# A change to a kernel

A Trainium2 kernel in Tile. Each change is traced through the code before it is run; then its result is given, and at the end why.

## The reference

~~~python
import numpy as np
import jax
import jax.numpy as jnp
def _softmax(x, axis=-1):
    return jax.nn.softmax(x, axis=axis)
def _gelu(x):
    return jax.nn.gelu(x, approximate=True)
def _silu(x):
    return jax.nn.silu(x)
def _sigmoid(x):
    return jax.nn.sigmoid(x)
def _layernorm(x, axis=-1, eps=1e-05):
    m = jnp.mean(x, axis=axis, keepdims=True)
    v = jnp.var(x, axis=axis, keepdims=True)
    return (x - m) / jnp.sqrt(v + eps)
def _scatter_add(tgt, idx, src, axis=0):
    return tgt.at[idx].add(src)
def _segment_sum(src, seg, n):
    return jax.ops.segment_sum(src, seg, n)
kernel_name = 'mk_gnn_preln_d1_gnn_r8_c1a144'
def setup_inputs(seed: int=0):
    np.random.seed(seed)
    _w = jnp.asarray
    def _rec_inputs():
        import jax
        import jax.numpy as jnp
        _gk = jax.random.key(seed)
        x = -0.0005121 + 1.001 * jax.random.normal(jax.random.fold_in(_gk, 1), (12500, 64), jnp.float32)
        _s = jax.random.randint(jax.random.fold_in(_gk, 2), (200000,), 0, 12500, jnp.int32)
        _d = jax.random.randint(jax.random.fold_in(_gk, 3), (200000,), 0, 12500, jnp.int32)
        _loop = jnp.arange(12500, dtype=jnp.int32)
        src = jnp.concatenate([_s, _d, _loop])
        dst = jnp.concatenate([_d, _s, _loop])
        _o = jnp.argsort(dst, stable=True)
        src = src[_o]
        dst = dst[_o]
        edge_attr_32 = -9.77346e-05 + 0.999888 * jax.random.normal(jax.random.fold_in(_gk, 12), (412500, 32), jnp.float32)
        return (x, src, dst, edge_attr_32)
    x, src, dst, edge_attr_32 = _rec_inputs()
    def _L0_gnn_setup():
        import jax, jax.numpy as jnp
        import numpy as np
        N_NODES = 6250
        N_EDGES = 200000
        NODE_DIM = 64
        EDGE_DIM = 32
        UNITS = 64
        def _glorot(key, shape):
            fan_in, fan_out = (shape[0], shape[1])
            lim = jnp.sqrt(6.0 / (fan_in + fan_out))
            return jax.random.uniform(key, shape, jnp.float32, -lim, lim)
        key = jax.random.key(seed)
        ks = jax.random.split(key, 16)
        msg_in = 2 * NODE_DIM + EDGE_DIM
        upd_in = NODE_DIM + UNITS
        return {'node_features': jax.random.normal(ks[0], (N_NODES, NODE_DIM), jnp.float32), 'edge_features': jax.random.normal(ks[1], (N_EDGES, EDGE_DIM), jnp.float32), 'senders': jax.random.randint(ks[2], (N_EDGES,), 0, N_NODES, jnp.int32), 'receivers': jnp.sort(jax.random.randint(ks[3], (N_EDGES,), 0, N_NODES, jnp.int32)), 'W1': _glorot(ks[4], (msg_in, UNITS)), 'b1': jnp.zeros((UNITS,), jnp.float32), 'W2': _glorot(ks[5], (UNITS, UNITS)), 'b2': jnp.zeros((UNITS,), jnp.float32), 'Wa1': _glorot(ks[6], (msg_in, UNITS)), 'ba1': jnp.zeros((UNITS,), jnp.float32), 'Wa2': _glorot(ks[7], (UNITS, 1)), 'ba2': jnp.zeros((1,), jnp.float32), 'Wu1': _glorot(ks[8], (upd_in, UNITS)), 'bu1': jnp.zeros((UNITS,), jnp.float32), 'Wu2': _glorot(ks[9], (UNITS, UNITS)), 'bu2': jnp.zeros((UNITS,), jnp.float32)}
    _L0_gnn_all = _L0_gnn_setup()
    _L0_gnn_in = {k: v for k, v in _L0_gnn_all.items() if k in ('W1', 'b1', 'W2', 'b2', 'Wa1', 'ba1', 'Wa2', 'ba2', 'Wu1', 'bu1', 'Wu2', 'bu2')}
    del _L0_gnn_all
    return {'x': x, 'src': src, 'dst': dst, 'edge_attr_32': edge_attr_32, 'L0_gnn_W1': _L0_gnn_in['W1'], 'L0_gnn_b1': _L0_gnn_in['b1'], 'L0_gnn_W2': _L0_gnn_in['W2'], 'L0_gnn_b2': _L0_gnn_in['b2'], 'L0_gnn_Wa1': _L0_gnn_in['Wa1'], 'L0_gnn_ba1': _L0_gnn_in['ba1'], 'L0_gnn_Wa2': _L0_gnn_in['Wa2'], 'L0_gnn_ba2': _L0_gnn_in['ba2'], 'L0_gnn_Wu1': _L0_gnn_in['Wu1'], 'L0_gnn_bu1': _L0_gnn_in['bu1'], 'L0_gnn_Wu2': _L0_gnn_in['Wu2'], 'L0_gnn_bu2': _L0_gnn_in['bu2']}
def reference(x, src, dst, edge_attr_32, L0_gnn_W1, L0_gnn_b1, L0_gnn_W2, L0_gnn_b2, L0_gnn_Wa1, L0_gnn_ba1, L0_gnn_Wa2, L0_gnn_ba2, L0_gnn_Wu1, L0_gnn_bu1, L0_gnn_Wu2, L0_gnn_bu2):
    import jax
    import jax.numpy as jnp
    def _L0_gnn_ref(node_features, edge_features, senders, receivers, W1, b1, W2, b2, Wa1, ba1, Wa2, ba2, Wu1, bu1, Wu2, bu2):
        import jax, jax.numpy as jnp
        import numpy as np
        N_NODES = 6250
        N_EDGES = 200000
        NODE_DIM = 64
        EDGE_DIM = 32
        UNITS = 64
        def _glorot(key, shape):
            fan_in, fan_out = (shape[0], shape[1])
            lim = jnp.sqrt(6.0 / (fan_in + fan_out))
            return jax.random.uniform(key, shape, jnp.float32, -lim, lim)
        act = jax.nn.swish
        msg_in = jnp.concatenate([node_features[senders], node_features[receivers], edge_features], axis=-1)
        messages = act(msg_in @ W1 + b1) @ W2 + b2
        att_logits = act(msg_in @ Wa1 + ba1) @ Wa2 + ba2
        att = jax.nn.softmax(att_logits, axis=0)
        messages = messages * att
        aggregated = jax.ops.segment_sum(messages, receivers, num_segments=node_features.shape[0])
        upd_in = jnp.concatenate([node_features, aggregated], axis=-1)
        return act(upd_in @ Wu1 + bu1) @ Wu2 + bu2
    h = jnp.maximum(_layernorm(x, axis=-1), 0.0)
    x = x + _L0_gnn_ref(h, edge_attr_32, src, dst, L0_gnn_W1, L0_gnn_b1, L0_gnn_W2, L0_gnn_b2, L0_gnn_Wa1, L0_gnn_ba1, L0_gnn_Wa2, L0_gnn_ba2, L0_gnn_Wu1, L0_gnn_bu1, L0_gnn_Wu2, L0_gnn_bu2)
    return x
~~~

## The kernel

This version passes the check below. Parts that the changes do not touch are left out, as marked.

~~~python
from contextlib import ExitStack
import concourse.bass as bass
import concourse.tile as tile
from concourse import bass_isa, mybir
from concourse._compat import with_exitstack
from concourse.masks import make_identity
F32 = mybir.dt.float32
I32 = mybir.dt.int32
AF = mybir.ActivationFunctionType
ALU = mybir.AluOpType
AX = mybir.AxisListType
ENG = mybir.EngineType
PSUM = bass.MemoryType.PSUM
DRAM = bass.MemoryType.DRAM
P = 128
EP = 128
D = 64
DE = 32
U = 64
C = 2 * U
S1 = U + 1
K = 8
G = 16
R = 32
SHIFT = 8
W = R + SHIFT
WR = 64
H = K // 2
E2 = H * EP
B = 4
NQ = 4
NC = 8
TABLES = 4
EVERY = 3
PHASE = 1
SLOTS = (((0, 24), (24, 24)), ((48, 24), (72, 12)), ((84, 24), (108, 20)))
ROUND = 12582912.0
WIDE = 128
EPS = 1e-5
NEG = -3.0e38
BIG = 3.0e38
PARTS = [("pair", 4 * C), ("we", C), ("bias", C), ("wu2h", 2 * D), ("wa2", U), ("bu2", D), ("w_bu", U),
         ("w2b", U), ("wu1a", U), ("wu2", D), ("ba2", 1), ("w_bup", 2 * U), ("bu1", 1)]
HALVED = 4
WHY = "a receiver's number; windows past the last node are padded"
@with_exitstack
def gnn_kernel(ctx: ExitStack, tc: tile.TileContext, n_edges, x, src, src_row, dst, dst_row, first, edge,
               weights, out):
    nc = tc.nc
    NB = x.shape[0] // P
    T = src.shape[1]
    NG = T // K
    NP = NB * P
    CB = 14 if NB % 14 == 0 else 2
    full = n_edges // EP
    const = ctx.enter_context(tc.tile_pool(name="const", bufs=1))
    dram = ctx.enter_context(tc.tile_pool(name="dram", bufs=1, space=DRAM))
    ts_d = dram.tile([NP, C], F32, name="ts_d")
    tr_d = dram.tile([NP + WR, C], F32, name="tr_d")
    hT_d = dram.tile([2 * D, NB // 2, P], F32, name="hT_d")
    bu_d = dram.tile([U, NB, P], F32, name="bu_d")
    NT = -(-NB // NC)
    bq_d = dram.tile([NT, P, P // 2 * NC], F32, name="bq_d")
    xb_d = dram.tile([NT, P, NC * D], F32, name="xb_d")
    ident = const.tile([P, P], F32, name="ident")
    make_identity(nc, ident)
    w_all = const.tile([P, sum(n for _, n in PARTS)], F32, name="w_all")
    part, at = {}, 0
    for name, n in PARTS:
        part[name] = w_all[:, at:at + n]
        at += n
    nh = sum(n for _, n in PARTS[:HALVED])
    w_pair = part["pair"].rearrange("p (r n) -> p r n", r=2)
# ... lines 74 to 79 left out
    src_full = const.tile([P, T], I32, name="src_sb")
    src_sb = src_full[:EP]
    base_sb = const.tile([1, NG + 1], I32, name="base_sb")
    iota_w = const.tile([P, 2, W], F32, name="iota_w")
    nc.gpsimd.iota(iota_w, pattern=[[-SHIFT, 2], [1, W]], base=0, channel_multiplier=0,
                   allow_small_or_imprecise_dtypes=True)
    iota_p = const.tile([P, 1], F32, name="iota_p")
# ... lines 87 to 89 left out
    real = const.tile([EP, K], F32, name="real")
# ... lines 91 to 93 left out
    unreal = const.tile([EP, K], F32, name="unreal")
    nc.vector.tensor_scalar(unreal, real, 1.0, BIG, op0=ALU.subtract, op1=ALU.mult)
    zero = const.tile([P, P], F32, name="zero")
    nc.vector.memset(zero, 0.0)
    dloc = const.tile([EP, T], F32, name="dloc")
    bj = const.tile([P, NG, 2], F32, name="bj")
    hT = const.tile([2 * D, NB // 2, P], F32, name="hT")
    far = const.tile([EP, 3], F32, name="far")
    wrong = const.tile([EP, 1], I32, name="wrong")
    gather = ctx.enter_context(tc.tile_pool(name="gather", bufs=7))
    with tc.tile_pool(name="node1", bufs=1) as node1, \
            tc.tile_pool(name="node", bufs=2) as node, \
            tc.tile_pool(name="node_ps", bufs=2, space=PSUM) as node_ps:
        x_v = x.rearrange("(p b) d -> p b d", b=NB)
        sizes = [8] + [min(CB, NB - 16 - c) for c in range(0, NB - 16, CB)] + [8] if NB > 16 else [NB]
        chunks = [(sum(sizes[:i]), n) for i, n in enumerate(sizes)]
        xcs = []
        for c, n in chunks:
            xc = node.tile([P, CB, D], F32, name="xc", bufs=min(len(chunks), 8))[:, :n, :]
            nc.sync.dma_start(xc, x_v[:, c:c + n, :])
            xcs.append(xc)
            if c == chunks[min(1, len(chunks) - 1)][0]:
                nc.sync.dma_start(w_all[:, :nh], weights[:, :nh])
                nc.sync.dma_start(w_all[:, nh:], weights[:, nh:])
        nc.sync.dma_start(src_full, src)
        nc.sync.dma_start(base_sb[:, :NG], first)
        dst_full = node1.tile([P, T], I32, name="dst_sb")
        nc.sync.dma_start(dst_full, dst)
        dst_sb = dst_full[:EP]
        base_full = node1.tile([P, NG], I32, name="base_p")
        base_p = base_full[:EP]
        nc.sync.dma_start(base_full, bass.AP(tensor=first.tensor, offset=first.offset,
                                             ap=[[0, P], [1, NG]]))
        pin = tc.keep_in_program_order
        def windows():
            pin(nc.vector.tensor_tensor(dloc.rearrange("p (g k) -> p g k", k=K),
                                        dst_sb.rearrange("p (g k) -> p g k", k=K),
                                        base_p[:, :, None].to_broadcast([EP, NG, K]), ALU.subtract))
            last4 = dloc.rearrange("p (g k) -> p g k", k=K)[:, :, H:]
            pin(nc.vector.tensor_scalar(last4, last4, -float(SHIFT), None, op0=ALU.add))
            pin(nc.vector.tensor_tensor(dloc[:, T - K:], dloc[:, T - K:], real, ALU.mult))
            for h in range(2):
                pin(nc.vector.tensor_scalar(bj[:, :, h], base_full, iota_p, float(SHIFT * h),
                                            op0=ALU.add, op1=ALU.add))
            fall = node1.tile([EP, NG - 1], F32, name="fall")
            pin(nc.vector.tensor_tensor(fall, base_p[:, :NG - 1], base_p[:, 1:], ALU.subtract))
            pin(nc.vector.tensor_reduce(far[:, 2:3], fall, AX.X, ALU.max))
        eps = node1.tile([P, 1], F32, name="eps")
        nc.vector.memset(eps, EPS)
        pin(nc.scalar.activation(node1.tile([P, 1], F32, name="spare"), eps, AF.Sqrt))
        xms, sqs, rstds, hs, tss = ({} for _ in range(5))
        def squares(i):
            subtract(i)
            square(i)
        def subtract(i):
            n = chunks[i][1]
            total = node.tile([P, CB], F32, name="total")[:, :n]
            pin(nc.vector.tensor_reduce(total, xcs[i], AX.X, ALU.add))
            xm = xms[i] = node.tile([P, CB, D], F32, name="xm", bufs=3)[:, :n, :]
            pin(nc.vector.scalar_tensor_tensor(xm, total[:, :, None].to_broadcast([P, n, D]), -1.0 / D,
                                               xcs[i], op0=ALU.mult, op1=ALU.add))
        def square(i):
            n = chunks[i][1]
            sq = sqs[i] = node.tile([P, CB, D], F32, name="sq", bufs=3)[:, :n, :]
            pin(nc.scalar.activation(sq, xms[i], AF.Square))
        def totals(i):
            n = chunks[i][1]
            rstd = rstds[i] = node.tile([P, CB], F32, name="rstd")[:, :n]
            pin(nc.vector.tensor_reduce(rstd, sqs.pop(i), AX.X, ALU.add))
        def deviation(i):
            pin(nc.scalar.activation(rstds[i], rstds[i], AF.Sqrt, bias=eps, scale=1.0 / D))
        def normal(i):
            n = chunks[i][1]
            rstd = rstds.pop(i)
            pin(nc.vector.reciprocal(rstd, rstd))
            h = hs[i] = node.tile([P, CB, D], F32, name="h")[:, :n, :]
            pin(nc.vector.scalar_tensor_tensor(h, xms.pop(i), 0.0,
                                               rstd[:, :, None].to_broadcast([P, n, D]),
                                               op0=ALU.max, op1=ALU.mult))
        def transpose(i):
            c, nn = chunks[i]
            h = hs.pop(i)
            pts = []
            for b in range(0, nn, 8):
                n = min(8, nn - b)
                pt = node_ps.tile([P, 4, P], F32, name="pt")
                for k in range(n // 2):
                    pin(nc.tensor.transpose(pt[:, k, :], h[:, b + 2 * k:b + 2 * k + 2, :], ident))
                q = (c + b) // 2
                pin(nc.scalar.copy(hT[:, q:q + n // 2, :], pt[:, :n // 2, :]))
        def senders(i, first, last):
            c, nn = chunks[i]
            last = min(last, nn)
            if first == 0:
                tss[i] = node.tile([P, CB, C], F32, name="ts")[:, :nn, :]
            ts = tss[i]
            for b in range(first, last, 4):
                m = min(4, last - b)
                pn = node_ps.tile([P, 4, C], F32, name="pn", bufs=4)
# ... lines 193 to 222 left out
        for c, nn in chunks:
            tr = node.tile([P, CB, C], F32, name="tr")[:, :nn, :]
            for b in range(0, nn, 4):
                n = min(4, nn - b)
                pn = node_ps.tile([P, 4, C], F32, name="pn", bufs=4)
# ... lines 228 to 240 left out
def node_bias(tc, b, v, work, ps):
    nc = tc.nc
    NB, w_bu = v["NB"], v["w_bu"]
    n = min(4, NB - b)
    hb = work.tile([D + 1, 4, P], F32, name="hb")
    nc.vector.memset(hb[D:, :, :], 1.0)
    for r in range(2):
        nc.sync.dma_start(hb[:D, r:n:2, :], v["hT_d"][r * D:(r + 1) * D, b // 2:(b + n) // 2, :])
    pb = ps.tile([P, 4, P], F32, name="mt")
    nc.tensor.matmul(pb[:U, :n, :], w_bu, hb[:, :n, :], start=True, stop=True)
    return pb[:U, :n, :]
def tile_bias(tc, c, first, v, work, ps, bus):
    nc = tc.nc
    pin = tc.keep_in_program_order
    m = min(NC, v["NB"] - c)
    if first:
        bus[c] = work.tile([U, P * NC], F32, name="bu", bufs=1)[:, :P * m]
    elif m <= 4:
        return
    i = 0 if first else 4
    n = min(4, m - i)
    pb = ps.tile([P, 4, P], F32, name="mt")[:, :n // 2, :]
    pin(nc.tensor.matmul(pb, v["w_bup"], v["hT"][:, (c + i) // 2:(c + i + n) // 2, :], start=True, stop=True))
    to = bus[c].rearrange("u (h k p b) -> u k h p b", h=2, k=2, b=m // 2)
    for b in range(i, i + n):
        r, k = b % 2, b // (m // 2)
        if b >= i + 2 and m // 2 > 1:
            continue
        q = 2 if m // 2 > 1 else 1
        rows = slice(r * U, (r + 1) * U)
        at = b - k * (m // 2)
        pin(nc.vector.tensor_scalar(
            to[:, k, :, :, at:at + 2 * q - 1:2],
            pb[rows, (b - i) // 2:(b - i) // 2 + q, :].rearrange("u q (h p) -> u h p q", h=2),
            v["bu1"][rows], None, op0=ALU.add))
def tile_bias_out(tc, c, v, bus):
    m = min(NC, v["NB"] - c)
    for h in range(2):
        tc.nc.sync.dma_start(v["bq_d"][c // NC, h * U:(h + 1) * U, :P // 2 * m],
                             bus[c][:, h * P // 2 * m:(h + 1) * P // 2 * m])
def halves(ap, c, n, k, NB):
    return ap.rearrange("(h p b) d -> p h b d", h=2, b=NB)[:, :, c + k * n // 2:c + (k + 1) * n // 2, :]
def tile_rest(tc, c, step, v, work, rest):
    nc = tc.nc
    n = min(NC, v["NB"] - c)
    if step == 0:
        xt = rest[c] = work.tile([P, 4 * P], F32, name="xt", bufs=1)[:, :n * D]
# ... lines 288 to 295 left out
    else:
        nc.sync.dma_start(v["xb_d"][c // NC, :, :n * D], rest.pop(c))
def one_pass(tc, n_edges, v):
    nc = tc.nc
    NB, T, NG, NP, NT = (v[k] for k in ("NB", "T", "NG", "NP", "NT"))
# ... lines 301 to 307 left out
    ACTS, WINS, AHEAD = 8, 3, 2
    starts = list(range(0, NG - 11, B)) + [NG - 11, NG - 9] + list(range(NG - 7, NG))
    NS = len(starts)
    batch = [sum(1 for i in starts if i <= g) - 1 for g in range(NG)]
    size = [e - i for i, e in zip(starts, starts[1:] + [NG])]
    pin = tc.keep_in_program_order
    with ExitStack() as ctx:
        keep = ctx.enter_context(tc.tile_pool(name="keep", bufs=1))
        NH = NP // 2
        sums = keep.tile([P, NH + 2 * W], F32, name="sums")
        stand = keep.tile([P, NH + 2 * W], F32, name="stand")
        bases = keep.tile([33, NG + 1], I32, name="bases")
        base_lo, base_hi = bases[0:1], bases[32:33]
        nc.vector.memset(base_lo, 0)
        nc.vector.memset(base_hi, 0)
        nc.vector.tensor_scalar(base_lo[:, :NG], base_sb[:, :NG], float(NH), float(W),
                                op0=ALU.min, op1=ALU.add)
        nc.vector.tensor_scalar(base_hi[:, :NG], base_sb[:, :NG], float(W - NH), 0.0,
                                op0=ALU.add, op1=ALU.max)
        nmax = keep.tile([P, NS + 1], F32, name="nmax")
        nc.vector.memset(nmax[:, 0:1], BIG)
        scale = keep.tile([P, NS], F32, name="scale")
        total = keep.tile([P, 1], F32, name="total")
        nc.vector.memset(total, 0.0)
        start = keep.tile([P, 2], F32, name="start")
        nc.vector.memset(start[:, 0:1], 0.0)
        nc.vector.memset(start[:, 1:2], BIG)
        ones = keep.tile([P, P], F32, name="ones")
        nc.vector.memset(ones, 1.0)
        inv = keep.tile([P, 1], F32, name="inv")
        eos = [keep.tile([P, NQ * H * P], F32, name=f"eo{i}") for i in range(2)]
        dbs = keep.tile([P, NQ * H * P], F32, name="dbs")
        hT = v["hT"].rearrange("d b p -> d (b p)")
        stack = keep.tile([2 * D, C], F32, name="stack")
        nc.vector.tensor_tensor(stack, v["w_pair"][:, 0, :C], v["w_pair"][:, 0, C:], ALU.add)
        half = keep.tile([P, 1], F32, name="half")
        nc.vector.memset(half[:D], 0.0)
        nc.vector.memset(half[D:], 1.0)
        w2u = keep.tile([S1, 2, U], F32, name="w2u")
        acts = [keep.tile([EP, K, S1], F32, name=f"acts{i}") for i in range(ACTS)]
        for a in acts:
            nc.vector.memset(a[:, :, U:S1], 1.0)
        wins = [keep.tile([P, 2, 2, C], F32, name=f"wins{i}") for i in range(WINS)]
# ... lines 351 to 355 left out
        with tc.tile_pool(name="work2", bufs=2) as work2, \
                tc.tile_pool(name="small", bufs=3) as small, \
                tc.tile_pool(name="pre_ps", bufs=AHEAD + 1, space=PSUM) as pre_ps, \
                tc.tile_pool(name="one_ps", bufs=1, space=PSUM) as one_ps:
            pes, gss, lgs, ps_, psums, sps, pps, ees, mts, nums, cols = ({} for _ in range(11))
            w2t_ps = one_ps.tile([P, 4, P], F32, name="mt")[:U, 0, :S1]
            nc.tensor.transpose(w2t_ps, w2b, ident[:S1, :S1])
            w2t = small.tile([U, S1], F32, name="w2t", bufs=1)
            nc.vector.tensor_copy(w2t, w2t_ps)
            w2u_ps = one_ps.tile([P, 4, P], F32, name="mt")[:S1, 0, :U]
            nc.tensor.matmul(w2u_ps, w2t, wu1a, start=True, stop=True)
            for h in range(2):
                nc.vector.tensor_copy(w2u[:, h, :], w2u_ps)
            chosen = {g for g in range(8, NG - 12) if g % EVERY == PHASE}
            def numbers(g):
                if g in chosen:
                    e = (g * K + K - 1) * EP
                    n = nums[g] = small.tile([P, EP], I32, name="num", bufs=2)
                    nc.sync.dma_start(n, bass.AP(tensor=v["src_row"].tensor,
                                                 offset=v["src_row"][:, e:].offset, ap=[[0, P], [1, EP]]))
            def places(g):
                if g not in chosen:
                    return
                n = nums[g]
                near = small.tile([1, EP], F32, name="near", bufs=1)
                to = small.tile([1, EP], I32, name="to", bufs=2)
                pin(nc.vector.tensor_scalar(to, n[0:1], 1, None, op0=ALU.logical_shift_right))
                m = NB // 2
                pin(nc.vector.tensor_scalar(near, to, 1.0 / m, 0.5 / m - 0.5, op0=ALU.mult, op1=ALU.add))
                pin(nc.vector.tensor_scalar(near, near, ROUND, None, op0=ALU.add))
                pin(nc.vector.tensor_scalar(near, near, ROUND, float(1 - m * P), op0=ALU.subtract, op1=ALU.mult))
                pin(nc.vector.scalar_tensor_tensor(to, to, float(P), near, op0=ALU.mult, op1=ALU.add))
                pin(nc.vector.tensor_scalar(n, n, 1, None, op0=ALU.bitwise_and))
                cols[g] = small.tile([P, EP], F32, name="cols", bufs=2), to
            def columns(g, first, n):
                if g not in chosen:
                    return
                to, at = cols[g]
                _, regs = nc.values_load_multi_w_load_instructions(
                    at[0:1, first:first + n], engines=[ENG.Activation], min_val=0, max_val=NP // 2 - 1,
                    skip_runtime_bounds_check_because=WHY)
                for i in range(n):
                    pin(nc.scalar.copy(to[:, first + i:first + i + 1], hT[:, bass.ds(regs[i], 1)]))
            def burst(g, k):
                for i in range(EVERY):
                    columns(g + 3 + i, *SLOTS[EVERY - 1 - i][k])
            at_sp, at_lo, at_hi, bus, rest = {}, {}, {}, {}, {}
            tr_w = bass.AP(tensor=tr_d.tensor, offset=tr_d.offset,
                           ap=[[C, NP + WR - SHIFT], [SHIFT * C, 2], [1, C]])
            def registers(g, engine, at, base=base_sb, top=NP - 1):
                n = min(NQ, NG + (base is not base_sb) - g)
                _, regs = nc.values_load_multi_w_load_instructions(
                    base[0:1, g:g + n], engines=[engine], min_val=0, max_val=top,
                    skip_runtime_bounds_check_because=WHY)
                for i in range(n):
                    at[g + i] = regs[i]
            def load(g):
                t = g * K
                if g % NQ == 0:
                    registers(g, ENG.SP, at_sp)
                full = gather.tile([P, K, C], F32, name="gs")
                gs = gss[g] = full[:EP]
                for j in range(K - (g in chosen)):
                    rows = WIDE if j in (2, 3) else EP
                    nc.gpsimd.indirect_dma_start(
                        out=full[:rows, j, :], out_offset=None, in_=ts_d[:, :],
                        in_offset=bass.IndirectOffsetOnAxis(ap=src_full[:rows, t + j:t + j + 1], axis=0))
                if g % NQ == 0:
                    n = min(NQ, NG - g) * E2
                    eo = eos[g // NQ % 2]
                    i = g // NQ % 2
                    db = dbs[i * WR:(i + 1) * WR].bitcast(I32)
                    for i in range(g, min(g + NQ, NG)):
                        e = slice((i - g) * E2, (i - g + 1) * E2)
                        ees[i] = eo[:, e], db[:, e]
                    nc.sync.dma_start(eo[WR:, :n],
                                      edge[:, g * E2:g * E2 + n])
                    for r in range(2):
                        nc.sync.dma_start(
                            db[r * R:(r + 1) * R, :n],
                            bass.AP(tensor=dst_row.tensor, offset=dst_row[r:r + 1, g * E2:].offset,
                                    ap=[[0, R], [1, n]]))
                eo, db = ees.pop(g)
                win = wins[g % WINS]
                for r in range(2):
                    nc.sync.dma_start(win[r * R:(r + 1) * R, :, r, :],
                                      tr_w[bass.ds(at_sp[g], R), :, :])
                for h in range(2):
                    e = slice(h * E2 // 2, (h + 1) * E2 // 2)
                    pin(nc.vector.tensor_scalar(eo[:WR, e], db[:, e], bj[g // NQ % 2 * WR:(g // NQ % 2 + 1) * WR, g, h:h + 1], None,
                                                op0=ALU.is_equal))
                pe = pes[g] = pre_ps.tile([P, K, C], F32, name="pe")[:EP]
                for q in range(H):
                    pin(nc.tensor.matmul(pe[:, 2 * q:2 * q + 2, :], eo[:, q * EP:(q + 1) * EP],
                                         win[:, q // 2, :, :], start=True,
                                         stop=q < H - 1 or g not in chosen))
                if g in chosen:
                    to, _ = cols[g]
                    pin(nc.vector.scalar_tensor_tensor(to, nums[g], half, to, op0=ALU.is_equal, op1=ALU.mult))
                    pin(nc.tensor.matmul(pe[:, K - 1, :], to, stack, start=False, stop=True))
            def begin(g):
                n = K - (g in chosen)
                pin(nc.vector.tensor_tensor(gss[g][:, :n, :], pes[g][:, :n, :], gss[g][:, :n, :], ALU.add))
                if n < K:
                    pin(nc.vector.tensor_copy(gss[g][:, n, :], pes[g][:, n, :]))
                pin(nc.scalar.activation(pes[g], gss[g], AF.Tanh))
            def end(g, then=None):
                s = batch[g]
                if g == starts[s]:
                    lgs[s] = small.tile([EP, B * K], F32, name="lg")
                gs, th = gss.pop(g), pes.pop(g)
                def message():
                    pin(nc.vector.scalar_tensor_tensor(acts[g % ACTS][:, :, 0:U], th[:, :, U:C], 1.0,
                                                       gs[:, :, U:C], op0=ALU.add, op1=ALU.mult))
                if g < NG - 1:
                    message()
                att = th[:, :, 0:U]
                pin(nc.vector.scalar_tensor_tensor(att, th[:, :, 0:U], 1.0, gs[:, :, 0:U],
                                                   op0=ALU.add, op1=ALU.mult))
                pin(nc.vector.tensor_tensor(att, att, wa2[:EP, None, :].to_broadcast([EP, K, U]),
                                            ALU.mult))
                k = (g - starts[s]) * K
                pin(nc.vector.tensor_reduce(lgs[s][:, k:k + K], att, AX.X, ALU.add))
# ... lines 479 to 484 left out
            def top(s):
                n = size[s] * K
                lg = lgs[s]
                pin(nc.vector.tensor_tensor(lg[:, :n], lg[:, :n], ba2_c[:EP].to_broadcast([EP, n]), ALU.add))
                if s == NS - 1:
                    pin(nc.vector.tensor_tensor(lg[:, n - K:n], lg[:, n - K:n], real, ALU.mult))
                    pin(nc.vector.tensor_tensor(lg[:, n - K:n], lg[:, n - K:n], unreal, ALU.add))
                mx = small.tile([EP, 1], F32, name="mx")
                pin(nc.vector.tensor_reduce(mx, lg[:, :n], AX.X, ALU.max))
                mt = one_ps.tile([P, 4, P], F32, name="mt")[:, 0, :EP]
                pin(nc.tensor.transpose(mt, mx.to_broadcast([EP, P]), ident[:EP, :EP]))
                return mt
            def weigh(s):
                n = size[s] * K
                gm = small.tile([P, 1], F32, name="gm")
                pin(nc.vector.tensor_reduce(gm, mts.pop(s), AX.X, ALU.max, negate=True))
                pin(nc.vector.tensor_tensor(nmax[:, s + 1:s + 2], gm, nmax[:, s:s + 1], ALU.min))
                fall = small.tile([P, 1], F32, name="fall")
                pin(nc.vector.tensor_tensor(fall, nmax[:, s + 1:s + 2], nmax[:, s:s + 1], ALU.subtract))
                pin(nc.scalar.activation(scale[:, s:s + 1], fall, AF.Exp))
                p = ps_[s] = small.tile([EP, B * K], F32, name="p")
                psum = small.tile([EP, 1], F32, name="psum")
                pin(nc.scalar.activation(p[:, :n], lgs.pop(s)[:, :n], AF.Exp, bias=nmax[:EP, s + 1:s + 2],
                                         accum_out=psum))
                psums[s] = psum
            def by_node(g):
                k = (g - starts[batch[g]]) * K
                wt = work2.tile([EP, K, W], F32, name="wt")
                p = ps_[batch[g]]
                for j in range(K):
                    pin(nc.vector.tensor_scalar(wt[:, j, :], iota_w[:EP, j // H, :],
                                                dloc[:, g * K + j:g * K + j + 1],
                                                p[:, k + j:k + j + 1],
                                                op0=ALU.is_equal, op1=ALU.mult))
                sp = sps[g] = one_ps.tile([P, 4, P], F32, name="sp")[:S1, 0, :W]
                for j in range(K):
                    pin(nc.tensor.matmul(sp, acts[g % ACTS][:, j, :], wt[:, j, :],
                                         start=j == 0, stop=j == K - 1))
            def out_of(g):
                sp = sps[g]
                ss = sps[g] = work2.tile([S1, W], F32, name="ss")
                pin(nc.scalar.copy(ss, sp))
            def project(g):
                pp = pps[g] = one_ps.tile([P, 4, P], F32, name="mt")[:, 0, :W]
                pin(nc.tensor.matmul(pp, w2u.rearrange("s h u -> s (h u)"), sps.pop(g),
                                     start=True, stop=True))
            def put(g, part=None):
# ... lines 532 to 535 left out
                for h, at in enumerate((at_lo, at_hi)):
                    rows, cols = slice(h * U, (h + 1) * U), bass.ds(at[g], W)
                    if part != "stand":
                        pp = pps[g]
                        if g == starts[s]:
                            pin(nc.vector.scalar_tensor_tensor(sums[rows, cols], sums[rows, cols],
                                                               scale[rows, s:s + 1], pp[rows],
                                                               op0=ALU.mult, op1=ALU.add))
                        else:
                            pin(nc.vector.tensor_tensor(sums[rows, cols], sums[rows, cols], pp[rows],
                                                        ALU.add))
                    if part != "sums":
                        pin(nc.vector.tensor_copy(stand[rows, cols],
                                                  nmax[rows, s + 1:s + 2].to_broadcast([U, W])))
            assert NB % 2 == 0 and NT <= 13
            bs, xs, spare = {}, {}, {}
            def width(t):
                return min(NC, NB - t * NC)
            def inputs(t):
                n = P // 2 * NC
                if t < 8:
                    i = (t // 4 + (NG - 1) // NQ + 1) % 2
                    bs[t], xs[t] = eos[i][:, t % 4 * n:(t % 4 + 1) * n], hT[:, t * n:(t + 1) * n]
                else:
                    gs = gather.tile([P, K, C], F32, name="gs").rearrange("p k c -> p (k c)")
                    bs[t], xs[t] = gs[:, :n], gs[:, n:]
                m = width(t)
                bs[t], xs[t] = bs[t][:, :P // 2 * m], xs[t][:, :m * D]
                nc.sync.dma_start(bs[t], bq_d[t, :, :P // 2 * m])
                nc.sync.dma_start(xs[t], xb_d[t, :, :m * D])
            at, weighed = [None, None], [0]
            def weigh_upto(s):
                while weighed[0] <= s:
                    weigh(weighed[0])
                    weighed[0] += 1
            def totals(s):
                pin(nc.vector.scalar_tensor_tensor(total[:EP], total[:EP], scale[:EP, s:s + 1], psums.pop(s),
                                                   op0=ALU.mult, op1=ALU.add))
            def sum_up(g):
                one, two = at
                if one is not None:
                    out_of(one)
                yield
                if two is not None:
                    put(two)
                yield
                if one is not None:
                    project(one)
                if g is not None:
                    s = batch[g]
                    weigh_upto(s)
                    if g == starts[s]:
                        totals(s)
                    by_node(g)
                at[:] = g, one
                yield
            for g in range(AHEAD):
                load(g)
            done = 0
            for g in range(NG):
# ... lines 596 to 604 left out
                if g < 4:
                    w = -(-(NH + 2 * W) // 4)
                    for k, table in enumerate((sums, stand)):
                        piece = table[:, g * w:min((g + 1) * w, NH + 2 * W)]
                        pin(nc.scalar.activation(
                            piece, start[:, k:k + 1].to_broadcast([P, piece.shape[1]]), AF.Copy))
                if more:
                    next(more)
                burst(g, 0)
                if g + AHEAD < NG:
                    load(g + AHEAD)
                numbers(g + 7)
                places(g + 6)
                if g >= 16 and g // 8 - 2 < NT and g % 8 in (1, 5):
                    tile_bias(tc, (g // 8 - 2) * NC, g % 8 == 1, v, work2, one_ps, bus)
                if more:
                    next(more)
                if g == NG - 1:
                    break
# ... lines 624 to 635 left out
                if 20 <= g < 27:
                    n = NB // 2 // 7
                    cut = slice((g - 20) * n, (g - 19) * n)
                    nc.sync.dma_start(v["hT_d"][:, cut, :], v["hT"][:, cut, :])
                if g == min(30, NG):
                    pin(nc.vector.tensor_reduce(far[:, 0:1], dloc, AX.X, ALU.max))
                    pin(nc.vector.tensor_scalar(far[:, 0:1], far[:, 0:1], -float(R - 1), None,
                                                op0=ALU.add))
                if g == min(40, NG):
                    pin(nc.vector.tensor_reduce(far[:, 1:2], dloc, AX.X, ALU.min, negate=True))
                if g == min(46, NG):
                    worst = small.tile([EP, 1], F32, name="worst", bufs=1)
                    pin(nc.vector.tensor_reduce(worst, far, AX.X, ALU.max))
                    worst_ps = one_ps.tile([P, 4, P], F32, name="mt")[:EP, 0, :EP]
                    pin(nc.tensor.transpose(worst_ps, worst.to_broadcast([EP, EP]), ident[:EP, :EP]))
                if g == min(47, NG):
                    pin(nc.vector.tensor_reduce(worst, worst_ps, AX.X, ALU.max))
                    pin(nc.vector.tensor_scalar(wrong, worst, 0.0, None, op0=ALU.is_gt))
# ... lines 654 to 659 left out
            tc.mark_branch_hint_location("again", "LikelyTaken",
                                         engines=[ENG.SP, ENG.DVE, ENG.PE, ENG.Activation])
            two, one = at[1], at[0]
            end(NG - 1, then=lambda: put(two))
            out_of(one)
# ... lines 665 to 672 left out
            free = [gather.tile([P, K, C], F32, name="gs").rearrange("p k c -> p (k c)") for _ in range(2)]
            free.append(hT[:, 8 * P // 2 * NC:8 * P // 2 * NC + K * C])
            uts, outs = ([f[:, i * P // 2 * NC:(i + 1) * P // 2 * NC] for f in free] for i in range(2))
            free_ps = [pre_ps.tile([P, K, C], F32, name="pe").rearrange("p k c -> p (k c)") for _ in range(3)]
# ... lines 677 to 679 left out
            def factor(t):
                n = width(t)
                if t in (1, 2):
                    acts_ps.append(one_ps.tile([P, 4, P], F32, name=(None, "sp", "mt")[t]).rearrange("p k c -> p (k c)"))
                fac = facs[t] = acts_ps[t % 3][:, :P // 2 * n]
                pin(nc.scalar.activation(fac.rearrange("u (p b) -> u p b", b=n),
                                         fv[:, :, t * NC:t * NC + n], AF.Exp, bias=last, scale=-1.0))
            def first(t):
                n = width(t)
                fac, ut = facs.pop(t), uts[t % 3][:, :P // 2 * n]
                for k in range(2):
                    pin(nc.vector.scalar_tensor_tensor(
                        ut.rearrange("u (k p i) -> u k p i", k=2, i=n // 2)[:, k],
                        sv[:, :, t * NC + k * n // 2:t * NC + (k + 1) * n // 2], inv,
                        fac.rearrange("u (p k i) -> u k p i", k=2, i=n // 2)[:, k],
                        op0=ALU.mult, op1=ALU.mult))
                pin(nc.gpsimd.tensor_tensor(ut, ut, bs.pop(t), ALU.add))
            def silu(t):
                n = P // 2 * width(t)
                ut, th = uts[t % 3][:, :n], acts_ps[t % 3][:, :n]
                pin(nc.scalar.activation(th, ut, AF.Tanh, scale=0.5))
                pin(nc.vector.scalar_tensor_tensor(ut, th, 1.0, ut, op0=ALU.add, op1=ALU.mult))
            def second(t):
                n = width(t) // 2
                uv = uts[t % 3][:, :P * n].rearrange("u (m i) -> u i m", i=n)
                po = pos[t] = free_ps[1 + t % 2][:, :H * 2 * D].rearrange("p (i h d) -> p i h d", h=2, d=D)[:, :n]
                for i in range(n):
                    pin(nc.tensor.matmul(po[:, i, :, :], uv[:, i], wu2h, start=True, stop=True))
            def rest(t):
                n = width(t)
                res = outs[t % 3][:, :n * D]
                rv, xv = (a.rearrange("p (h i d) -> p i h d", h=2, d=D) for a in (res, xs.pop(t)))
                pin(nc.vector.tensor_tensor(rv, pos.pop(t), xv, ALU.add))
                for k in range(2):
                    nc.sync.dma_start(
                        halves(v["out"], t * NC, n, k, NB),
                        res[k * P // 2:(k + 1) * P // 2].rearrange("p (h b d) -> p h b d", h=2, d=D))
            all_ps = one_ps.tile([P, 4, P], F32, name="mt")[:, 0, :]
# ... lines 718 to 735 left out
def general(tc, n_edges, v, dst):
    nc = tc.nc
    NB, T, NG, NP, CB, full = (v[k] for k in ("NB", "T", "NG", "NP", "CB", "full"))
    ident, src_sb, ts_d, tr_d, edge, dram = (
        v[k] for k in ("ident", "src_sb", "ts_d", "tr_d", "edge", "dram"))
    wa2, ba2_c, bu2_r, w2b, wu1a, wu2, bu_d, w_edge = (
        v[k] for k in ("wa2", "ba2_c", "bu2_r", "w2b", "wu1a", "wu2", "bu_d", "we"))
    with ExitStack() as ctx:
        keep = ctx.enter_context(tc.tile_pool(name="keep_g", bufs=1))
        act_d = dram.tile([EP, T, S1], F32, name="act_d")
        sum_d = [dram.tile([NP + P, S1], F32, name=f"sum_d{r}") for r in range(TABLES)]
        before = keep.tile([EP, EP], F32, name="before")
        nc.vector.memset(before, 1.0)
        nc.gpsimd.affine_select(before, before, pattern=[[-1, EP]], compare_op=ALU.is_gt, fill=0.0,
                                base=0, channel_multiplier=1)
        spare = keep.tile([EP, 1], F32, name="spare")
        nc.gpsimd.iota(spare, pattern=[[0, 1]], base=NP, channel_multiplier=1,
                       allow_small_or_imprecise_dtypes=True)
        dst_sb = keep.tile([EP, T], I32, name="dst_g")
        nc.sync.dma_start(dst_sb, dst)
        dstf = keep.tile([EP, T], F32, name="dstf")
        nc.vector.tensor_copy(dstf, dst_sb)
        logit = keep.tile([EP, T], F32, name="logit")
        zero = keep.tile([P, 9 * S1], F32, name="zero_g")
# ... lines 760 to 766 left out
        with tc.tile_pool(name="bu_g", bufs=2) as work, \
                tc.tile_pool(name="bu_g_ps", bufs=2, space=PSUM) as bu_ps:
            for b in range(0, NB, 4):
                n = min(4, NB - b)
                bu = work.tile([U, 4, P], F32, name="bu_g")[:, :n, :]
                nc.scalar.copy(bu, node_bias(tc, b, v, work, bu_ps))
                nc.sync.dma_start(bu_d[:, b:b + n, :], bu)
        with tc.tile_pool(name="gather_g", bufs=2) as gather, \
                tc.tile_pool(name="edge_g", bufs=2) as work, \
                tc.tile_pool(name="edge_g_ps", bufs=2, space=PSUM) as edge_ps:
            for g in range(0, T, G):
                ng = min(G, T - g)
                et = work.tile([DE, 2, G // 2 * EP], F32, name="et")
# ... lines 780 to 782 left out
                act = work.tile([EP, G, S1], F32, name="act")
                nc.vector.memset(act[:, :, U:S1], 1.0)
                for k in range(0, ng, K):
                    gs = gather.tile([EP, K, C], F32, name="gs_g")
                    gd = gather.tile([EP, K, C], F32, name="gd_g")
# ... lines 788 to 793 left out
                    pe = edge_ps.tile([P, K, C], F32, name="pe_g")[:EP]
# ... lines 795 to 801 left out
                    att = work.tile([EP, K, U], F32, name="att_g")
# ... lines 803 to 811 left out
        top = keep.tile([P, 1], F32, name="top")
        nc.vector.memset(top, NEG)
        nc.vector.tensor_reduce(top[:EP], logit, AX.X, ALU.max)
        top_all = keep.tile([P, 1], F32, name="top_all")
# ... lines 816 to 818 left out
        total = keep.tile([P, 1], F32, name="total_g")
        nc.vector.memset(total, 0.0)
        nc.vector.tensor_reduce(total[:EP], logit, AX.X, ALU.add)
        inv = keep.tile([P, 1], F32, name="inv_g")
        nc.gpsimd.partition_all_reduce(inv, total, P, bass_isa.ReduceOp.add)
        nc.vector.reciprocal(inv, inv)
        with tc.tile_pool(name="sums_g", bufs=2) as work, \
                tc.tile_pool(name="sums_g_ps", bufs=2, space=PSUM) as sums_ps:
            for g in range(0, T, G):
                ng = min(G, T - g)
                act = work.tile([EP, G, S1], F32, name="act")
                nc.sync.dma_start(act[:, :ng, :], act_d[:, g:g + ng, :])
                for k in range(0, ng, K):
                    t = g + k
                    mine = dstf[:, t:t + K]
                    row = sums_ps.tile([P, K, P], F32, name="row")[:EP, :, :EP]
# ... lines 835 to 837 left out
                    same = work.tile([EP, K, EP], F32, name="same")
                    nc.vector.tensor_tensor(same, row, mine[:, :, None].to_broadcast([EP, K, EP]), ALU.is_equal)
                    weight = work.tile([EP, K, EP], F32, name="weight")
# ... lines 841 to 843 left out
                    later = work.tile([EP, K], F32, name="later")
                    nc.vector.tensor_reduce(later, same, AX.X, ALU.max)
                    away = work.tile([EP, K], F32, name="away")
                    nc.vector.tensor_scalar(away, mine, -1.0, spare, op0=ALU.mult, op1=ALU.add)
                    nc.vector.tensor_tensor(away, away, later, ALU.mult)
                    to = work.tile([EP, K], I32, name="to")
                    nc.vector.tensor_tensor(to, away, mine, ALU.add)
                    ps = sums_ps.tile([P, K, P], F32, name="ps_g")[:EP]
# ... lines 852 to 854 left out
                    sm = work.tile([EP, K, S1], F32, name="sm")
# ... lines 856 to 864 left out
        with tc.tile_pool(name="upd_g", bufs=2) as work, \
                tc.tile_pool(name="upd_g_ps", bufs=2, space=PSUM) as upd_ps:
            for c in range(0, NB, CB):
                part = work.tile([P, TABLES, CB, S1], F32, name="part")
# ... lines 869 to 872 left out
                xc = work.tile([P, CB, D], F32, name="xc_g")
                nc.sync.dma_start(xc, x_v[:, c:c + CB, :])
                res = work.tile([P, CB, D], F32, name="res_g")
                for b in range(0, CB, 4):
                    n = min(4, CB - b)
                    pa = upd_ps.tile([S1, 4, P], F32, name="pa")
                    for i in range(n):
                        nc.tensor.transpose(pa[:, i, :], part[:, 0, b + i, :], ident)
                    sT = work.tile([S1, 4, P], F32, name="sT")
                    nc.vector.tensor_copy(sT[:, :n, :], pa[:, :n, :])
                    pg = upd_ps.tile([U, 4, P], F32, name="pg")
                    nc.tensor.matmul(pg[:, :n, :], w2b, sT[:, :n, :], start=True, stop=True)
                    aT = work.tile([U, 4, P], F32, name="aT")
                    nc.vector.tensor_scalar(aT[:, :n, :], pg[:, :n, :], inv[:U], None, op0=ALU.mult)
                    pu = upd_ps.tile([U, 4, P], F32, name="pu_g")
                    nc.tensor.matmul(pu[:, :n, :], wu1a, aT[:, :n, :], start=True, stop=True)
                    uT = work.tile([U, 4, P], F32, name="uT_g")
                    bb = work.tile([U, 4, P], F32, name="bb_g")
# ... lines 891 to 893 left out
                    po = upd_ps.tile([P, 4, D], F32, name="po_g")
# ... lines 895 to 900 left out
_WEIGHTS = ["W1", "b1", "W2", "b2", "Wa1", "ba1", "Wa2", "ba2", "Wu1", "bu1", "Wu2", "bu2"]
def _laid_out(w):
    import numpy as np
    first = np.concatenate([w["Wa1"], w["W1"]], axis=1)
# ... lines 905 to 920 left out
    part["bu1"][:, 0] = np.tile(w["bu1"], 2)
# ... lines 922 to 925 left out
def kernel(x, src, dst, edge_attr_32, **weights):
# ... lines 927 to 933 left out
    def padded(a, rows, mode="constant"):
        return np.pad(a, [(0, rows - a.shape[0])] + [(0, 0)] * (a.ndim - 1), mode=mode)
# ... lines 936 to 949 left out
    args = [nc.dram_tensor(k, v.shape, mybir.dt.from_np(v.dtype), kind="ExternalInput").ap()
            for k, v in arrays.items()]
    out = nc.dram_tensor("out_0_dram", (nb * P, D), F32, kind="ExternalOutput").ap()
# ... lines 953 to 957 left out
~~~

## The check

Each version is built for the chip and then run in the instruction-level simulator with its race detector on. The run must end, and the outputs must be finite and agree with the reference within bounds. A version can fail by a data race, a semaphore race, a deadlock, NaN or inf, wrong values, a read of memory that it has not written, or a refusal by the build. The simulator fills memory that was never written with NaN and refuses most reads of bytes that still belong to an earlier tile. Tile gives a tile its slot at its first write; tiles of one tag take their slots in the order in which the code first writes them, while other ready work may be reordered; a deadlock over slots is found when the kernel is built.

## Change 1, to the kernel above

~~~diff
--- before.py
+++ after.py
@@ -55,6 +55,7 @@
     full = n_edges // EP
     const = ctx.enter_context(tc.tile_pool(name="const", bufs=1))
     dram = ctx.enter_context(tc.tile_pool(name="dram", bufs=1, space=DRAM))
+    hT = const.tile([2 * D, NB // 2, P], F32, name="hT")
     ts_d = dram.tile([NP, C], F32, name="ts_d")
     tr_d = dram.tile([NP + WR, C], F32, name="tr_d")
     hT_d = dram.tile([2 * D, NB // 2, P], F32, name="hT_d")
@@ -97,7 +98,6 @@
     nc.vector.memset(zero, 0.0)
     dloc = const.tile([EP, T], F32, name="dloc")
     bj = const.tile([P, NG, 2], F32, name="bj")
-    hT = const.tile([2 * D, NB // 2, P], F32, name="hT")
     far = const.tile([EP, 3], F32, name="far")
     wrong = const.tile([EP, 1], I32, name="wrong")
     gather = ctx.enter_context(tc.tile_pool(name="gather", bufs=7))
@@ -391,11 +391,12 @@
                 if g not in chosen:
                     return
                 to, at = cols[g]
+                to8, hT8 = to.bitcast(mybir.dt.uint8), hT.bitcast(mybir.dt.uint8)
                 _, regs = nc.values_load_multi_w_load_instructions(
                     at[0:1, first:first + n], engines=[ENG.Activation], min_val=0, max_val=NP // 2 - 1,
                     skip_runtime_bounds_check_because=WHY)
                 for i in range(n):
-                    pin(nc.scalar.copy(to[:, first + i:first + i + 1], hT[:, bass.ds(regs[i], 1)]))
+                    pin(nc.scalar.copy(to8[:, 4 * (first + i):4 * (first + i + 1)], hT8[:, bass.ds(regs[i], 4)]))
             def burst(g, k):
                 for i in range(EVERY):
                     columns(g + 3 + i, *SLOTS[EVERY - 1 - i][k])
~~~

### Trace

1. The diff, in order.
 - Hunk 1 makes the `const` tile `hT` ([128, NB//2, 128] fp32) right after the pools open.
 - Hunk 2 deletes the later `hT = const.tile(...)` line with the same shape, pool and name.
 - Hunk 3 adds the views `to8` and `hT8` (uint8) in `columns`. Each ACT copy changes from one fp32 column, `hT[:, bass.ds(regs[i], 1)]`, to four uint8 columns, `hT8[:, bass.ds(regs[i], 4)]`. The destination becomes `to8[:, 4*(first+i):4*(first+i+1)]`.

2. Sizes. 12500 nodes with an even `NB` and P = 128 fit NB = 98, so NP = 12544, and 98 % 14 = 0. `hT` holds 49*128 = 6272 fp32 per partition, or 25088 bytes. 412500/128 gives 3223 edge tiles, padded to about T = 3224, so NG = 403.

3. Does the move of `hT` alter space or liveness? The pool has bufs=1, and shape and name are unchanged, so the total stays the same. The first writer is still `nc.scalar.copy(hT[:, q:q + n // 2, :], ...)` in `transpose`, and no printed line between the two places uses the name. In `one_pass`, `v["hT"].rearrange("d b p -> d (b p)")` gives a contiguous [128, 6272] view. The move changes nothing in the results.

4. Is the uint8 view legal? The Trainium skill's SBUF page says that a 1-byte dtype may start anywhere, so an odd byte start is legal. The fp32 view has a contiguous last dim, so as bytes it is [128, 25088]; `to8` is [128, 512]. The kernel already bitcasts an SBUF view in `dbs[...].bitcast(I32)`, though at equal width. ACT computes in fp32, where the integers 0..255 are exact, so a byte copy keeps each byte.

5. Does the destination cover every byte? The bursts for group 10 come at g = 5, 6 and 7. They use `SLOTS[0]` = (0,24),(24,24), then `SLOTS[1]` = (48,24),(72,12), then `SLOTS[2]` = (84,24),(108,20). Columns 0..127 become bytes 0..511 of `to8`, with no gap. The scaling on the destination side is right.

6. In what unit is the source register? `places` shifts the sender number n right by 1. With m = 49 it forms `near` = floor(to/49) = p by the ROUND trick, then multiplies it by 1 - 49*128. The result is `to*128 + near` = 128*(to - 49p) + p. For node p*98 + b this is 128*(b//2) + p, the fp32 column of `hT`. Its maximum is 48*128 + 127 = 6271, equal to `max_val=NP // 2 - 1`. No printed line multiplies it by 4.

7. Which bytes are read? On the uint8 view an offset counts one-byte elements. Register 0 reads bytes 0..3, which is right. Register 5 should read bytes 20..23 and reads 5..8: three bytes of column 1 and one of column 2. A middle value, 3000, reads bytes 3000..3003, which is column 750. The last, 6271, reads bytes 6271..6274, across columns 1567 and 1568. All are inside 25088 bytes and written by the node phase, so there is no bounds fault and no unwritten read. Every nonzero register fetches the wrong place.

8. Are the resulting floats finite? `h` is max(xm, 0)*rstd, so about half of the elements are positive with varied mantissas.
 - At register % 4 = 2, the upper two bytes of the new float are the low mantissa bytes of the next element. Exponent 255 needs seven bits of one byte and the top bit of the other all set, about 1 in 256 for a nonzero element.
 - At register % 4 = 3 the upper bytes are again mantissa bits plus one exponent bit, with a similar chance.
 - At register % 4 = 1 the exponent is even, because the sign bit from relu is zero; it can reach 254, a value near 1e38.
 About 130 chosen groups of 128 columns over 128 partitions give some two million floats, so thousands of NaN patterns appear.

9. Does the mask remove them? `(nums == half) * to` multiplies by 0 or 1, and 0*NaN is NaN. The `stack` matmul then sums over all 128 partitions into `pe[:, K - 1, :]`. `begin` copies that into `gs` and applies Tanh. Attention products, `lgs`, Exp with `accum_out`, and `total` all follow, so the softmax denominator spreads NaN. `by_node` is printed and contracts `acts` with `wt` over edges. Parts of `end` are left out, but its printed multiplies already carry NaN.

10. Is there an ordering fault? The copies stay pinned on ACT, read the same tile and write the same `cols` buffer. The vector mask and the matmul still consume `to` afterwards. No wait is removed, and Tile generates the semaphores from the tile accesses.

11. Weighing. The certain fault is the element index used as a byte offset. It gives wrong columns for nearly every copied sender in the chosen groups, and the straddled bytes form NaN and enormous values before any output comparison. The forecast is NaN or inf, ahead of plain wrong values; a refusal of the narrowing bitcast is a lesser possibility.

Verdict before the run: it produces NaN or inf (chance of passing: 2 in 100).

### Result

The version produced NaN or inf.

~~~text
NonfiniteError: cols_947 has 15 nan elements, 0.091552734375%
~~~

## Trying a fix

Step 7 found it: element indices used as byte offsets in `hT8`. Steps 8 and 9 explain the NaN: `cols_947` is a `cols` tile of 128 by 128 elements, of which 15 are 0.0916%. `places` must supply byte offsets; scaling there needs no further register arithmetic.

~~~diff
--- before.py
+++ after.py
@@ -384,6 +384,6 @@
                 pin(nc.vector.tensor_scalar(near, to, 1.0 / m, 0.5 / m - 0.5, op0=ALU.mult, op1=ALU.add))
                 pin(nc.vector.tensor_scalar(near, near, ROUND, None, op0=ALU.add))
-                pin(nc.vector.tensor_scalar(near, near, ROUND, float(1 - m * P), op0=ALU.subtract, op1=ALU.mult))
-                pin(nc.vector.scalar_tensor_tensor(to, to, float(P), near, op0=ALU.mult, op1=ALU.add))
+                pin(nc.vector.tensor_scalar(near, near, ROUND, float(4 * (1 - m * P)), op0=ALU.subtract, op1=ALU.mult))
+                pin(nc.vector.scalar_tensor_tensor(to, to, float(4 * P), near, op0=ALU.mult, op1=ALU.add))
                 pin(nc.vector.tensor_scalar(n, n, 1, None, op0=ALU.bitwise_and))
                 cols[g] = small.tile([P, EP], F32, name="cols", bufs=2), to
@@ -394,5 +394,5 @@
                 to8, hT8 = to.bitcast(mybir.dt.uint8), hT.bitcast(mybir.dt.uint8)
                 _, regs = nc.values_load_multi_w_load_instructions(
-                    at[0:1, first:first + n], engines=[ENG.Activation], min_val=0, max_val=NP // 2 - 1,
+                    at[0:1, first:first + n], engines=[ENG.Activation], min_val=0, max_val=4 * (NP // 2 - 1),
                     skip_runtime_bounds_check_because=WHY)
                 for i in range(n):
~~~

The result becomes 4 * (128 * (b // 2) + p), at most 25084, so each four-byte read covers one whole float inside the 25088-byte row. The products stay below 2^24, exact in fp32, and no tile or instruction is added. The remaining risk is a second fault in the uint8 copies, such as the float view's tracking of byte writes; the failing run reached a filled `cols` tile, which speaks against a build refusal. Chance of passing: 90 in 100.

The patched version passed the check.

The run confirms that scaling the offset in `places` is enough; the patched version was not run on a chip. The patch cures the fault: the register now holds a byte offset, with `max_val` scaled alike. It gives up no part of the change and adds no wait. After the scaling, the only printed reader of the int32 `to` is the register load in `columns`, so no other printed line needs mending. The three edited lines were run together, so none is proven alone.

## Why change 1 failed

The rule comes from the code: an index counts elements of the view's dtype, so a register that served the fp32 view must be multiplied by 4 for the uint8 view. In the kernel before the change, `hT[:, bass.ds(regs[i], 1)]` used the number in the fp32 elements in which `places` computes it. A chip would fetch the same wrong bytes (not run).

The trace in hindsight. The forecast was right, by the true cause. Steps 6 and 7 decided it. Step 8 explains why the failure is NaN: its 1 in 256, taken over two residues of four and about half the elements, gives about 16 per tile, close to the reported count. Its group count, 127 for `g % EVERY == PHASE`, fits "About 130". The patched version passed with the uint8 copies kept, which settles the doubt in step 11 about the narrowing bitcast. The spread through Tanh and the denominator in step 9 was not seen in a run, and part of it rests on left-out lines of `end`.

To carry over. When an access is bitcast to a dtype of another width, check that every runtime register indexing it, with its `max_val`, is rescaled as well as the static slices. Misaligned bytes of floats can form NaN at a rate that can be computed.
